# A change to a kernel

A Trainium2 kernel in Tile for eight cores. Each change is traced through the code before it is run; then its result is given, and at the end why.

## The inputs

From the reference program:

~~~python
kernel_name = 'mk_conv_seq_d1_conv_nchw256_22ac59'
~~~

The reference program's inputs, by name, type and shape, before any split over the cores:

~~~text
x: bfloat16 [8, 256, 56, 56]
L0_conv_xq_w: bfloat16 [512, 128]
L0_conv_xq_b: bfloat16 [512]
L0_conv_xk_w: bfloat16 [512, 128]
L0_conv_xk_b: bfloat16 [512]
L0_conv_xv_w: bfloat16 [512, 128]
L0_conv_xv_b: bfloat16 [512]
L0_conv_xp_w: bfloat16 [128, 512]
L0_conv_xp_b: bfloat16 [128]
L0_conv_rel_x: bfloat16 [4, 3136]
L0_conv_yq_w: bfloat16 [512, 128]
L0_conv_yq_b: bfloat16 [512]
L0_conv_yk_w: bfloat16 [512, 128]
L0_conv_yk_b: bfloat16 [512]
L0_conv_yv_w: bfloat16 [512, 128]
L0_conv_yv_b: bfloat16 [512]
L0_conv_yp_w: bfloat16 [128, 512]
L0_conv_yp_b: bfloat16 [128]
L0_conv_rel_y: bfloat16 [4, 3136]
L0_conv_cp_w: bfloat16 [256, 256]
L0_conv_cp_b: bfloat16 [256]
L0_conv_m1_w: bfloat16 [512, 256]
L0_conv_m1_b: bfloat16 [512]
L0_conv_m2_w: bfloat16 [256, 512]
L0_conv_m2_b: bfloat16 [256]
L0_conv_ls1: bfloat16 [256, 1, 1]
L0_conv_ls2: bfloat16 [256, 1, 1]
~~~

## The kernel

This version passes the check below. Lines that stand in the diff are not repeated here, as marked.

~~~python
from contextlib import ExitStack
from concourse import bass, mybir
from concourse.libnrt import get_dma_mask_from_physical, logical_to_physical_core_id, PhysicalAddress
BF = mybir.dt.bfloat16
F32 = mybir.dt.float32
I32 = mybir.dt.int32
AF = mybir.ActivationFunctionType
ALU = mybir.AluOpType
AX = mybir.AxisListType
ET = mybir.EngineType
L = 56
ROWS = (0, 4, 1, 5, 2, 6, 3, 7)
NP = L * L
NPAD = 64 * L
G = 7
RG = 8
C = RG * L
SCALE = 128 ** -0.5
S_LO = 4.3e-18
# ... lines 20 to 25 stand in the diff
    nc = tc.nc
    out = outs[0]
    P = "L0_conv_"
    w = {k[len(P):]: v for k, v in ins.items() if k.startswith(P)}
    x = ins["x"]
    with ExitStack() as es:
        cp = es.enter_context(tc.sbuf_pool(name="const", bufs=1))
        fb = es.enter_context(tc.sbuf_pool(name="exact", bufs=1))
        st = es.enter_context(tc.sbuf_pool(name="stage", bufs=2))
# ... lines 35 to 44 stand in the diff
            wts[b] = cp.tile([128, 4, 4, 128], BF, name=f"wts{b}")
            wq[b] = wts[b][:, 0, :, :]
            wk[b] = wts[b][:, 1, :, :]
            wv[b] = wts[b][:, 2, :, :]
            wpT[b] = wts[b][:, 3, :, :]
            relt[b] = cp.tile([128, 4, L], BF, name=f"rel{b}")
            xs[b] = cp.tile([128, NPAD], BF, name=f"xs{b}")
        brow = cp.tile([32, 128], BF, name="brow")
        qrow = cp.tile([8, 128], BF, name="qrow")
        ROW = {}
        bias_dmas = {"yq_b": (qrow[0:4, :], w["yq_b"][:].rearrange("(n p) -> n p", p=128)), "xq_b": (qrow[4:8, :], w["xq_b"][:].rearrange("(n p) -> n p", p=128))}
        r0 = 0
        for nm, n in (("yv_b", 4), ("xv_b", 4), ("yp_b", 1), ("xp_b", 1), ("cp_b", 2), ("m1_b", 4), ("m2_b", 2), ("ls1", 2), ("ls2", 2)):
            ROW[nm] = r0
            src = w[nm]
            src = src[:, 0, 0] if nm.startswith("ls") else src[:]
            bias_dmas[nm] = (brow[r0:r0 + n, :], src.rearrange("(n p) -> n p", p=128))
            r0 += n
        NB = r0
        def bload(eng, nm):
            o, s = bias_dmas[nm]
            eng.dma_start(out=o, in_=s)
        def wload(eng, t, nm):
            eng.dma_start(out=t[:], in_=w[nm][:, :].rearrange("(n d) c -> d n c", d=128))
        def xload(eng, b, lo, hi):
            h0 = 0 if b == "x" else 128
            eng.dma_start(out=xs[b][:, lo * L:hi * L], in_=x[0, h0:h0 + 128, lo:hi, :].rearrange("c h w -> c (h w)"))
        def relload(eng, b):
            for half in range(2):
                ap = bass.AP(tensor=w[f"rel_{b}"], offset=0, ap=[[1, L], [NP, 4], [1, L]])
                eng.dma_start(out=relt[b][half * 64:half * 64 + L, :, :], in_=ap)
        wload(nc.sync, wq["y"], "yq_w")
        wload(nc.scalar, wk["y"], "yk_w")
# ... lines 78 to 102 stand in the diff
        flip = cp.tile([128, 128], BF, name="flip")
        nc.gpsimd.memset(flip[:], 0.0)
        for lo in (0, 64):
            nc.gpsimd.affine_select(out=flip[:, lo:lo + 64], in_=flip[:, lo:lo + 64], compare_op=ALU.not_equal, fill=1.0, base=-55 - lo, pattern=[[1, 64]], channel_multiplier=1)
        nc.gpsimd.memset(xs["y"][:, NP:NPAD], 0.0)
        nc.gpsimd.memset(xs["x"][:, NP:NP + 64], 0.0)
        expB = {b: cp.tile([128, 4, L], BF, name=f"expB{b}") for b in ("y", "x")}
        nc.gpsimd.memset(expB["y"][:], 0.0)
        ones32 = cp.tile([128, 32], BF, name="ones32")
        nc.gpsimd.memset(ones32[:], 0.0)
        nc.gpsimd.memset(ones32[0:64, 0:16], 1.0)
        nc.gpsimd.memset(ones32[64:128, 16:32], 1.0)
        sel = cp.tile([128, 2, 2, 64], BF, name="sel")
        nc.gpsimd.memset(sel[:], 0.0)
        for lo in (0, 64):
            nc.gpsimd.affine_select(out=sel[lo:lo + 64], in_=sel[lo:lo + 64], compare_op=ALU.not_equal, fill=1.0, base=0, pattern=[[-32, 2], [-16, 2], [0, 64]], channel_multiplier=1)
        nc.gpsimd.memset(expB["x"][:], 0.0)
        ones1 = cp.tile([128, 1], BF, name="ones1")
# ... lines 121 to 126 stand in the diff
        }
        def xw(b, r):
            if b == "x":
                return xs["x"][:, r * L:r * L + 64]
            return xrows["y"][:, r, 0:64]
        bT = cp.tile([128, 32], F32, name="bT")
        bTb = cp.tile([128, 32], BF, name="bTb")
        qTb = cp.tile([128, 8], BF, name="qTb")
        def bcol(nm, i=0):
            return bT[:, ROW[nm] + i:ROW[nm] + i + 1]
        A, u, W2, pbv = {}, {}, {}, {}
        for b in ("y", "x"):
            A[b] = cp.tile([128, 4, 128], BF, name=f"A{b}")
# ... lines 140 to 297 stand in the diff
                for b in ("y", "x"):
                    gs = [g for bb, g in groups if bb == b]
                    if gs:
                        exact(b, gs)
# ... lines 302 to 311 stand in the diff
            lo, hi = gs[0] * RG, (gs[-1] + 1) * RG
            arows = a["x"][:].rearrange("c (r p) -> c r p", p=L) if b == "x" else a["y"][:].rearrange("c (p r) -> c r p", r=L)
            with tc.For_i(lo, hi) as i:
                xd = xrows[b][:, bass.ds(i, 1), 0:L]
                xr = fb.tile([128, L], BF, name="xr")
                XP = fb.tile([128, 4, 14], BF, name="fXP")
                Q = fb.tile([128, 4, L], BF, name="fQ")
                Y = fb.tile([128, 4, L], BF, name="fY")
                Lb = fb.tile([64, 4, L], F32, name="Lb")
                mx = fb.tile([64, 4], F32, name="mx")
                sm = fb.tile([64, 4], F32, name="sm")
                Pb = fb.tile([64, 4, L], BF, name="Pb")
                PT = fb.tile([64, 4, L], BF, name="PT")
# ... lines 325 to 335 stand in the diff
                nc.vector.tensor_reduce(out=mx[0:L], in_=Lb[0:L], op=ALU.max, axis=AX.X)
                nc.vector.tensor_tensor(out=Lb[0:L], in0=Lb[0:L], in1=mx[0:L].unsqueeze(2).broadcast_to([L, 4, L]), op=ALU.subtract)
                nc.scalar.activation(Lb[0:L], Lb[0:L], AF.Exp)
# ... lines 339 to 460 stand in the diff
~~~

## The check

Each version is built for the chip and then run in the instruction-level simulator with its race detector on. The run must end, and the outputs must be finite and agree with the reference within bounds. A version can fail by a data race, a semaphore race, a deadlock, NaN or inf, wrong values, a read of memory that it has not written, or a refusal by the build. The simulator fills memory that was never written with NaN and refuses most reads of bytes that still belong to an earlier tile. Tile gives a tile its slot at its first write; tiles of one tag take their slots in the order in which the code first writes them, while other ready work may be reordered; a deadlock over slots is found when the kernel is built.

## Change 1, to the kernel above

~~~diff
--- before.py
+++ after.py
@@ -20,6 +20,41 @@
 SAFE_HI = 2.0e16
 BIAS_HI = 20.0
 NWARM = 48
+PAIRS = 3
+SINGLES = 2
+GUARDS = ((0, 1, 2), (3, 4, 5, 6))
+PE_BCAST = (12, 13)
+ORDER = """
+Am:y/0/3 Ae:y/0/-1 pad:y0/0/-1 QA:0/0/4 qT/0/0 QA:1/0/1 qe/0/-1 Um:y/0/2 QB:0/0/3 pad:y1/0/-1 QC:0/0/0 Ue:y/0/-1 qa:0/1/-1 qa:1/0/-1 QC:1/0/2 QC:2/0/1
+qc:0/0/-1 qb:0/1/-1 qc:1/1/-1 QB:1/0/4 qb:1/0/-1 Bm:y/0/3 L:0/0/0 Be:y/0/-1 ex:0/0/-1 qc:2/0/-1 QA:2/0/4 QC:3/0/2 QB:2/0/3 qa:2/0/-1 QB:3/0/1
+qb:3/1/-1 E2:0/0/-1 L:1/0/0 ex:1/0/-1 E2:1/0/-1 qc:3/0/-1 qb:2/0/-1 Am:x/0/4 QB:4/0/2 QC:4/0/1 Ae:x/0/-1 qb:4/0/-1 QA:3/0/3 qa:3/0/-1 qc:4/0/-1
+L:2/0/0 ex:2/0/-1 QB:5/0/4 QA:4/0/2 QA:5/0/3 qb:5/0/-1 L:3/0/1 qa:5/0/-1 qa:4/1/-1 ex:3/0/-1 S:0/0/4 S:1/0/0 cl:0/0/-1 QC:5/0/2 cl:1/0/-1 E2:2/0/-1
+E2:3/0/-1 QB:6/0/3 qc:5/0/-1 ln:0/0/-1 rx:0/0/-1 L:4/0/1 ln:1/0/-1 qb:6/0/-1 QA:6/0/4 ex:4/0/-1 QC:6/0/0 QC:7/0/2 qc:6/0/-1 Um:x/0/3 qa:6/0/-1 L:5/0/1
+Ue:x/0/-1 qc:7/0/-1 rx:1/0/-1 QB:7/0/4 ex:5/0/-1 QC:8/0/0 qc:8/0/-1 qb:7/1/-1 QA:7/0/3 L:6/0/1 S:2/0/4 cl:2/0/-1 E2:4/0/-1 ex:6/0/-1 pad:x0/0/-1
+qa:7/1/-1 QC:9/0/2 qc:9/1/-1 Wm:y0/0/0 Wm:y1/0/1 ln:2/0/-1 QB:8/0/4 Wa:y0/0/-1 QB:9/0/3 Bm:x/0/2 en:0/1/-1 rx:2/0/-1 en:1/1/-1 Wa:y1/0/-1 Be:x/0/-1
+qb:9/0/-1 qb:8/0/-1 Wb:y1/0/-1 S:3/0/3 S:4/0/2 Wb:y0/0/-1 bT/0/4 cl:3/0/-1 ln:3/0/-1 V1:0/0/1 v1:0/0/-1 cl:4/0/-1 V0:0/0/0 E2:5/1/-1 L:7/0/2 v0:0/1/-1
+QA:8/0/3 ex:7/0/-1 QC:10/0/1 rx:3/0/-1 be/0/-1 V0:1/0/0 qc:10/0/-1 V1:1/0/2 ln:4/0/-1 PJ:0/0/4 qa:8/0/-1 v0:1/1/-1 Pm:y/0/3 rx:4/0/-1 E2:6/0/-1
+v1:1/0/-1 L:8/0/1 Pe:y/0/-1 XP:0/0/-1 QC:11/0/0 ex:8/0/-1 QA:9/0/3 QA:10/0/2 en:2/0/-1 qc:11/0/-1 V1:2/0/1 qa:9/0/-1 cols/0/-1 qa:10/0/-1 S:5/0/3
+S:6/0/0 pe:0/0/-1 v1:2/0/-1 V0:2/0/2 cl:6/0/-1 QA:11/0/4 cl:5/0/-1 QB:10/0/0 E2:7/1/-1 ln:6/0/-1 xb:0/0/-1 QB:11/0/3 v0:2/0/-1 PJ:1/0/1 XP:1/0/-1
+ln:5/0/-1 qa:11/1/-1 en:3/0/-1 PJ:2/0/4 rx:5/0/-1 XP:2/0/-1 pe:1/0/-1 rx:6/0/-1 qb:10/1/-1 E2:8/1/-1 V0:3/0/2 XP:3/0/-1 V1:3/0/1 qb:11/0/-1 v0:3/0/-1
+L:9/0/0 ex:9/0/-1 pe:2/0/-1 QA:12/0/3 v1:3/0/-1 QC:12/0/2 qa:12/1/-1 en:4/1/-1 S:7/0/4 L:10/0/0 ex:10/0/-1 qc:12/0/-1 V1:4/0/1 cl:7/0/-1 V0:4/0/2
+ln:7/0/-1 S:8/0/3 QC:13/0/0 v0:4/0/-1 PJ:3/0/4 E2:9/0/-1 v1:4/1/-1 cl:8/0/-1 rx:7/0/-1 ck:x/0/-1 XP:4/0/-1 qc:13/1/-1 en:5/0/-1 S:9/0/1 cl:9/0/-1
+ln:8/0/-1 L:11/0/2 ln:9/0/-1 en:6/0/-1 rx:8/0/-1 V0:5/0/1 E2:10/0/-1 ex:11/0/-1 Wm:x0/0/0 PJ:4/0/3 pe:3/0/-1 XP:5/0/-1 rx:9/0/-1 V1:5/0/2 v0:5/0/-1
+Wa:x0/0/-1 Wb:x0/1/-1 V1:6/0/0 S:10/0/4 v1:5/0/-1 pe:4/0/-1 cl:10/0/-1 V0:6/0/1 ck:y/0/-1 QB:12/0/3 v1:6/0/-1 Pm:x/0/4 Pe:x/0/-1 qb:12/0/-1 Wm:x1/0/2
+PJ:5/0/4 pad:x1/0/-1 v0:6/0/-1 en:7/0/-1 V1:7/0/0 V0:7/0/1 F1:0/0/-1 ln:10/0/-1 Wa:x1/0/-1 Wb:x1/1/-1 rx:10/0/-1 PJ:6/0/3 XP:6/0/-1 en:8/0/-1 L:12/0/2
+v1:7/0/-1 V0:8/0/0 pe:5/0/-1 v0:7/0/-1 V1:8/0/1 ex:12/0/-1 en:9/0/-1 E2:11/0/-1 PJ:7/0/4 XP:7/0/-1 pe:6/0/-1 v0:8/0/-1 v1:8/1/-1 E2:12/0/-1 V0:9/0/2
+v0:9/0/-1 S:11/0/3 cl:11/0/-1 pe:7/0/-1 V1:9/0/0 PJ:8/0/1 v1:9/0/-1 XP:8/1/-1 pe:8/0/-1 QA:13/0/3 F2:0/0/2 PJ:9/0/4 en:10/0/-1 qa:13/0/-1 ln:11/0/-1
+F3:0/0/-1 rx:11/0/-1 S:12/0/0 V1:10/0/1 V0:10/0/2 XP:9/0/-1 pe:9/0/-1 IF:0/0/-1 v1:10/0/-1 cl:12/0/-1 QB:13/0/3 v0:10/1/-1 CP:0/0/0 qb:13/1/-1
+L:13/0/1 xb:1/0/-1 ln:12/0/-1 ce:0/0/-1 CP:1/0/2 ce:1/0/-1 MA:0/0/0 rx:12/0/-1 ex:13/0/-1 gA:0/0/-1 MB:0/0/1 E2:13/1/-1 MB:1/0/2 xb:2/1/-1 nb:0/1/-1
+gB:0/0/-1 XP:10/1/-1 CP:2/0/0 gB:1/0/-1 xb:3/0/-1 M2:0/0/1 MA:1/0/2 ce:2/0/-1 MA:2/0/0 oe:0/0/-1 gA:1/0/-1 en:11/0/-1 S:13/0/4 V0:11/0/1 gA:2/0/-1
+nb:1/0/-1 sn:0/0/-1 v0:11/0/-1 R:12/0/2 en:12/0/-1 XP:11/0/-1 nb:2/0/-1 PJ:10/0/3 V1:11/0/0 V1:12/0/2 cl:13/0/-1 ln:13/0/-1 rx:13/0/-1 M2:1/0/1
+v1:11/1/-1 v1:12/1/-1 xb:4/0/-1 MB:2/0/0 PJ:11/0/4 oe:1/0/-1 gB:2/0/-1 pe:10/0/-1 pe:11/0/-1 sn:1/0/-1 R:13/0/2 en:13/0/-1 V0:12/0/1 v0:12/0/-1
+M2:2/0/0 XP:12/0/-1 F1:1/0/-1 V0:13/0/1 v0:13/1/-1 V1:13/0/2 PJ:12/0/3 pe:12/0/-1 v1:13/0/-1 F2:1/0/4 F3:1/0/-1 XP:13/0/-1 PJ:13/0/1 pe:13/0/-1
+st:0/0/-1 st:1/0/-1 IF:1/0/-1 oe:2/0/-1 CP:3/0/2 ce:3/0/-1 CP:4/0/1 MB:3/0/0 xb:5/0/-1 MA:3/0/2 nb:3/1/-1 ce:4/0/-1 MA:4/0/1 gB:3/0/-1 gA:3/0/-1
+gA:4/0/-1 M2:3/0/0 oe:3/0/-1 xb:6/0/-1 MB:4/0/2 nb:4/1/-1 CP:5/0/1 sn:2/0/-1 CP:6/0/0 ce:5/0/-1 nb:5/0/-1 gB:4/0/-1 M2:4/0/2 ce:6/0/-1 MA:5/0/1
+oe:4/0/-1 gA:5/0/-1 MB:5/0/0 gB:5/0/-1 nb:6/1/-1 MB:6/0/2 gB:6/0/-1 MA:6/0/1 gA:6/0/-1 M2:5/0/0 sn:3/0/-1 sn:4/0/-1 oe:5/0/-1 sn:5/0/-1 M2:6/0/2
+oe:6/0/-1 sn:6/0/-1 st:2/0/-1 st:3/0/-1 st:4/0/-1 st:5/0/-1 st:6/0/-1
+"""
 def input_shard_spec():
     return {"x": (("core_a", "core_b", "hbm"), None, None, None)}
 def kernel(tc, ins, outs):
@@ -35,10 +70,17 @@
         ps = es.enter_context(tc.psum_pool(name="ps", bufs=1))
         rp = es.enter_context(tc.sbuf_pool(name="recv", bufs=1))
         recv = [rp.tile([128, 7, 2, C], BF, name=f"recv{g}") for g in range(G)]
-        def one(dt=F32):
-            return ps.tile([128, 2048 // mybir.dt.size(dt)], dt, name="one", tag="one", bufs=2)
-        def big():
-            return ps.tile([128, 2, 512], F32, name="big", tag="big", bufs=3)
+        def one(slot, dt=F32):
+            n = 2048 // mybir.dt.size(dt)
+            if slot < PAIRS:
+                return ps.tile([128, 2 * n], dt, name="pair", tag=f"P{slot}", bufs=1)[:, 0:n]
+            return ps.tile([128, n], dt, name="sing", tag=f"S{slot}", bufs=1)[:]
+        def two(slot):
+            return ps.tile([128, 2, 512], F32, name="pair", tag=f"P{slot}", bufs=1)
+        fbn = [0]
+        def fone(dt=F32):
+            fbn[0] ^= 1
+            return one(PAIRS + fbn[0], dt)
         wq, wk, wv, wpT, relt, xs = {}, {}, {}, {}, {}, {}
         wts = {}
         for b in ("y", "x"):
@@ -78,25 +120,19 @@
         xload(nc.sync, "y", 0, 28)
         xload(nc.scalar, "y", 28, 56)
         bload(nc.sync, "yq_b")
+        relload(nc.sync, "y")
         bload(nc.sync, "xq_b")
-        relload(nc.sync, "y")
         nc.scalar.preload_act_table_set("natural_log_exp_and_others")
         wload(nc.sync, wv["y"], "yv_w")
-        for nm in ("yv_b", "xv_b", "yp_b", "xp_b", "cp_b", "m1_b", "m2_b", "ls1", "ls2"):
-            bload(nc.sync, nm)
         wload(nc.sync, wq["x"], "xq_w")
         wload(nc.sync, wk["x"], "xk_w")
-        nc.sync.dma_start_transpose(wpT["y"][:], w["yp_w"][:, :])
         xload(nc.sync, "x", 0, 56)
-        relload(nc.sync, "x")
-        wload(nc.sync, wv["x"], "xv_w")
         cpT = cp.tile([128, 2, 256], BF, name="cpT")
         m1T = cp.tile([128, 2, 512], BF, name="m1T")
         m2T = cp.tile([128, 4, 256], BF, name="m2T")
-        nc.sync.dma_start_transpose(wpT["x"][:], w["xp_w"][:, :])
-        nc.sync.dma_start_transpose(cpT[:], w["cp_w"][:, :])
-        nc.sync.dma_start_transpose(m1T[:], w["m1_w"][:, :])
-        nc.sync.dma_start_transpose(m2T[:], w["m2_w"][:, :])
+        nc.sync.dma_start_transpose(wpT["y"][:], w["yp_w"][:, :])
+        for nm in ("yv_b", "xv_b", "yp_b", "xp_b", "cp_b", "m1_b", "m2_b", "ls1", "ls2"):
+            bload(nc.sync, nm)
         ident = cp.tile([128, 128], BF, name="ident")
         nc.gpsimd.memset(ident[:], 0.0)
         nc.gpsimd.affine_select(out=ident[:], in_=ident[:], compare_op=ALU.not_equal, fill=1.0, base=0, pattern=[[-1, 128]], channel_multiplier=1)
@@ -121,6 +157,10 @@
         nc.gpsimd.memset(ones1[:], 1.0)
         vals = cp.tile([128, 4 * G + 2], F32, name="vals")
         nc.vector.memset(vals[:], 0.0)
+        XTf = {"x": cp.tile([128, 4 * G, 128], BF, name="XTfx"), "y": recv[4][:].rearrange("p a m c -> p (a m c)")[:, 0:4 * G * 128].rearrange("p (m c) -> p m c", c=128)}
+        padt = {b: recv[5 + i][:].rearrange("p a m c -> p (a m c)")[:, 0:NPAD].rearrange("c (r p) -> c r p", p=64) for i, b in enumerate(("y", "x"))}
+        for b in ("y", "x"):
+            nc.gpsimd.memset(padt[b][:, :, L:64], 0.0)
         xrows = {
             "x": xs["x"][:].rearrange("c (r p) -> c r p", p=L),
             "y": xs["y"][:].rearrange("c (p r) -> c r p", r=L),
@@ -140,158 +180,280 @@
             u[b] = cp.tile([128, 4], F32, name=f"u{b}")
             W2[b] = cp.tile([128, 4, 4, 128], BF, name=f"W2{b}")
             pbv[b] = cp.tile([128, 4], BF, name=f"pbv{b}")
-        def prep_qb():
-            pt = one(BF)
-            nc.tensor.transpose(pt[:, 0:8], qrow[:, :], ident[0:8, 0:8])
-            nc.vector.tensor_copy(qTb[:], pt[:, 0:8])
-        def prep_bias():
-            pt = one(BF)
-            nc.tensor.transpose(pt[:, 0:NB], brow[0:NB, :], ident[0:NB, 0:NB])
-            nc.vector.tensor_copy(bT[:, 0:NB], pt[:, 0:NB])
-            nc.vector.tensor_copy(bTb[:, 0:NB], pt[:, 0:NB])
-        def prep_A(b):
-            p0 = one()
+        tl, run = {}, {}
+        cur = {"tab": "E"}
+        BR = ("y", "x")
+        def table(nm):
+            if cur["tab"] != nm:
+                cur["tab"] = nm
+                nc.scalar.preload_act_table_set("natural_log_exp_and_others" if nm == "E" else "gelu_and_others")
+        def task(f):
+            run[f.__name__[2:]] = f
+            return f
+        @task
+        def t_qT(i, alt, sl):
+            tl["qT"] = one(sl, BF)
+            nc.tensor.transpose(tl["qT"][:, 0:8], qrow[:, :], ident[0:8, 0:8])
+        @task
+        def t_qe(i, alt, sl):
+            nc.vector.tensor_copy(qTb[:], tl["qT"][:, 0:8])
+        @task
+        def t_bT(i, alt, sl):
+            tl["bT"] = one(sl, BF)
+            nc.tensor.transpose(tl["bT"][:, 0:NB], brow[0:NB, :], ident[0:NB, 0:NB])
+        @task
+        def t_be(i, alt, sl):
+            nc.vector.tensor_copy(bT[:, 0:NB], tl["bT"][:, 0:NB])
+            nc.vector.tensor_copy(bTb[:, 0:NB], tl["bT"][:, 0:NB])
+        @task
+        def t_Am(b, alt, sl):
+            p = tl["A" + b] = one(sl)
             for n in range(4):
-                nc.tensor.matmul(p0[:, n * 128:(n + 1) * 128], wq[b][:, n, :], wk[b][:, n, :], start=True, stop=True)
-            nc.scalar.activation(A[b][:].rearrange("p n c -> p (n c)"), p0[:], AF.Copy, scale=SCALE)
-        def prep_u(b):
-            p1 = one()
+                nc.tensor.matmul(p[:, n * 128:(n + 1) * 128], wq[b][:, n, :], wk[b][:, n, :], start=True, stop=True)
+        @task
+        def t_Ae(b, alt, sl):
+            nc.scalar.activation(A[b][:].rearrange("p n c -> p (n c)"), tl["A" + b], AF.Copy, scale=SCALE)
+        @task
+        def t_Um(b, alt, sl):
+            p = tl["U" + b] = one(sl)
+            o = 0 if b == "y" else 4
             for n in range(4):
-                nc.tensor.matmul(p1[:, n:n + 1], wk[b][:, n, :], qTb[:, (0 if b == "y" else 4) + n:(0 if b == "y" else 4) + n + 1], start=True, stop=True)
-            nc.vector.tensor_scalar(u[b][:], p1[:, 0:4], SCALE, None, ALU.mult)
-        def prep_B(b):
-            p4 = one()
+                nc.tensor.matmul(p[:, n:n + 1], wk[b][:, n, :], qTb[:, o + n:o + n + 1], start=True, stop=True)
+        @task
+        def t_Ue(b, alt, sl):
+            nc.vector.tensor_scalar(u[b][:], tl["U" + b][:, 0:4], SCALE, None, ALU.mult)
+        @task
+        def t_Bm(b, alt, sl):
+            p = tl["B" + b] = one(sl)
             for lo in (0, 64):
-                nc.tensor.matmul(p4[lo:lo + 64, 0:4 * L], flip[lo:lo + L, lo:lo + 64], relt[b][lo:lo + L, :, :].rearrange("p a b -> p (a b)"), start=True, stop=True)
+                nc.tensor.matmul(p[lo:lo + 64, 0:4 * L], flip[lo:lo + L, lo:lo + 64], relt[b][lo:lo + L, :, :].rearrange("p a b -> p (a b)"), start=True, stop=True)
+        @task
+        def t_Be(b, alt, sl):
+            table("E")
             for lo in (0, 64):
-                nc.scalar.activation(expB[b][lo:lo + L, :, :].rearrange("p a b -> p (a b)"), p4[lo:lo + L, 0:4 * L], AF.Exp)
-        def prep_chk(b):
-            sq = st.tile([128, 4 * L], F32, name="lnS")
+                nc.scalar.activation(expB[b][lo:lo + L, :, :].rearrange("p a b -> p (a b)"), tl["B" + b][lo:lo + L, 0:4 * L], AF.Exp)
+        @task
+        def t_ck(b, alt, sl):
+            sq = st.tile([128, 4 * L], F32, name="Sc")
             rv = relt[b][0:L, :, :].rearrange("p a b -> p (a b)")
-            c = 4 * G + (0 if b == "y" else 1)
+            c = 0 if b == "y" else 1
             nc.vector.tensor_tensor(out=sq[0:L, :], in0=rv, in1=rv, op=ALU.mult)
             nc.vector.tensor_scalar(sq[0:L, :], sq[0:L, :], SAFE_HI / BIAS_HI ** 2, None, ALU.mult, ALU.max, accum_out=vals[0:L, c:c + 1])
-        def prep_W2(b, h):
-            p2 = big()
+        @task
+        def t_Wm(i, alt, sl):
+            b, h = i[0], int(i[1])
+            p = tl["W" + i] = two(sl)
             for n2 in range(2):
-                nc.tensor.matmul(p2[:, n2, :], wv[b][:, 2 * h + n2, :], wpT[b][:].rearrange("p k c -> p (k c)"), start=True, stop=True)
-            for n2 in range(2):
-                (nc.scalar.copy if n2 else nc.vector.tensor_copy)(W2[b][:, 2 * h + n2, :, :].rearrange("p k c -> p (k c)"), p2[:, n2, :])
-        def prep_pbv(b):
-            p3 = one()
+                nc.tensor.matmul(p[:, n2, :], wv[b][:, 2 * h + n2, :], wpT[b][:].rearrange("p k c -> p (k c)"), start=True, stop=True)
+        def wevac(i, n2, act):
+            b, h = i[0], int(i[1])
+            (nc.scalar.copy if act else nc.vector.tensor_copy)(W2[b][:, 2 * h + n2, :, :].rearrange("p k c -> p (k c)"), tl["W" + i][:, n2, :])
+        @task
+        def t_Wa(i, alt, sl):
+            wevac(i, 0, alt == 1)
+        @task
+        def t_Wb(i, alt, sl):
+            wevac(i, 1, alt == 0)
+        @task
+        def t_Pm(b, alt, sl):
+            p = tl["P" + b] = one(sl)
             for k in range(4):
-                nc.tensor.matmul(p3[:, 0:4], wpT[b][:, k, :], bTb[:, ROW[f"{b}v_b"]:ROW[f"{b}v_b"] + 4], start=(k == 0), stop=(k == 3))
-            nc.vector.tensor_scalar(pbv[b][:], p3[:, 0:4], bcol(f"{b}p_b"), None, ALU.add)
+                nc.tensor.matmul(p[:, 0:4], wpT[b][:, k, :], bTb[:, ROW[f"{b}v_b"]:ROW[f"{b}v_b"] + 4], start=(k == 0), stop=(k == 3))
+        @task
+        def t_Pe(b, alt, sl):
+            nc.vector.tensor_scalar(pbv[b][:], tl["P" + b][:, 0:4], bcol(f"{b}p_b"), None, ALU.add)
+        @task
+        def t_pad(i, alt, sl):
+            b, h = i[0], int(i[1])
+            e = nc.vector if alt == 1 else nc.gpsimd
+            g0, g1 = (0, 3) if h == 0 else (3, G)
+            for s in range(2):
+                dst = padt[b].rearrange("c (m s) p -> c m s p", s=2)[:, g0 * 4:g1 * 4, s, 0:L].rearrange("c (g q) p -> c g q p", q=4)
+                src = xrows[b][:, :, 0:L].rearrange("c (g s q) p -> c g s q p", s=2, q=4) if b == "y" else xs["x"][:, 0:NP].rearrange("c (g s q p) -> c g s q p", s=2, q=4, p=L)
+                e.tensor_copy(dst, src[:, g0:g1, s, :, :])
+            nc.sync.dma_start_transpose(XTf[b][:, g0 * 4:g1 * 4, :], padt[b].rearrange("c r p -> c (r p)")[:, g0 * 512:g1 * 512])
+            if i == "y1":
+                relload(nc.sync, "x")
+                wload(nc.sync, wv["x"], "xv_w")
+                nc.sync.dma_start_transpose(wpT["x"][:], w["xp_w"][:, :])
         cb = cp.tile([128, 2], F32, name="cb")
         b2 = cp.tile([128, 2], F32, name="b2")
-        def prep_cols():
+        @task
+        def t_cols(i, alt, sl):
             nc.gpsimd.tensor_tensor(out=cb[:], in0=bT[:, ROW["cp_b"]:ROW["cp_b"] + 2], in1=bT[:, ROW["ls1"]:ROW["ls1"] + 2], op=ALU.mult)
             nc.gpsimd.tensor_tensor(out=b2[:], in0=bT[:, ROW["m2_b"]:ROW["m2_b"] + 2], in1=bT[:, ROW["ls2"]:ROW["ls2"] + 2], op=ALU.mult)
         a = {b: cp.tile([128, NP], BF, name=f"a{b}") for b in ("y", "x")}
         seq = [("y", g) for g in range(G)] + [("x", g) for g in range(G)]
         T = len(seq)
-        Scs = {}
-        Qs, XTs, E2s, Rs, Ens, Ys, XPs = {}, {}, {}, {}, {}, {}, {}
-        def s_Q(t):
+        Scs, Qs, Es, E2s, Rs, Rbs, Ens, Ys, XPs = {}, {}, {}, {}, {}, {}, {}, {}, {}
+        def rows_of(t):
             b, g = seq[t]
-            Q = Qs[t] = st.tile([128, 4, C], BF, name="Q", bufs=3)
-            xr = xrows[b][:, g * RG:(g + 1) * RG, 0:L]
-            def mm(p, n):
-                nc.tensor.matmul(p.rearrange("c (r q) -> c r q", q=L), A[b][:, n, :], xr, start=True, stop=True)
-            p = one()
-            mm(p[:, 0:C], 0)
-            nc.scalar.activation(Q[:, 0, :], p[:, 0:C], AF.Identity, bias=u[b][:, 0:1])
-            p = big()
+            return b, xrows[b][:, g * RG:(g + 1) * RG, 0:L]
+        def getq(t):
+            if t not in Qs:
+                Qs[t] = st.tile([128, 4, C], BF, name="Q", bufs=3)
+            return Qs[t]
+        def qmm(p, t, n):
+            b, xr = rows_of(t)
+            nc.tensor.matmul(p.rearrange("c (r q) -> c r q", q=L), A[b][:, n, :], xr, start=True, stop=True)
+        def qev(t, n, p, act):
+            b = seq[t][0]
+            if act:
+                nc.scalar.activation(getq(t)[:, n, :], p, AF.Identity, bias=u[b][:, n:n + 1])
+            else:
+                nc.vector.tensor_scalar(getq(t)[:, n, :], p, u[b][:, n:n + 1], None, ALU.add)
+        @task
+        def t_QA(t, alt, sl):
+            p = tl[f"QA{t}"] = one(sl)
+            qmm(p[:, 0:C], t, 0)
+        @task
+        def t_qa(t, alt, sl):
+            qev(t, 0, tl[f"QA{t}"][:, 0:C], alt == 0)
+        @task
+        def t_QB(t, alt, sl):
+            p = tl[f"QB{t}"] = one(sl)
+            qmm(p[:, 0:C], t, 1)
+        @task
+        def t_qb(t, alt, sl):
+            qev(t, 1, tl[f"QB{t}"][:, 0:C], alt == 1)
+        @task
+        def t_QC(t, alt, sl):
+            p = tl[f"QC{t}"] = two(sl)
             for n2 in range(2):
-                mm(p[:, n2, 0:C], 2 + n2)
-            nc.vector.tensor_tensor(out=Q[:, 2:4, :], in0=p[:, :, 0:C], in1=u[b][:, 2:4].unsqueeze(2).broadcast_to([128, 2, C]), op=ALU.add)
-            p = big()
-            mm(p[:, 0, 0:C], 1)
-            nc.vector.tensor_scalar(Q[:, 1, :], p[:, 0, 0:C], u[b][:, 1:2], None, ALU.add)
-        def s_L(t):
+                qmm(p[:, n2, 0:C], t, 2 + n2)
+        @task
+        def t_qc(t, alt, sl):
+            p = tl[f"QC{t}"]
+            if alt == 1:
+                for n2 in range(2):
+                    qev(t, 2 + n2, p[:, n2, 0:C], True)
+            else:
+                nc.vector.tensor_tensor(out=getq(t)[:, 2:4, :], in0=p[:, :, 0:C], in1=u[seq[t][0]][:, 2:4].unsqueeze(2).broadcast_to([128, 2, C]), op=ALU.add)
+        @task
+        def t_L(t, alt, sl):
             b, g = seq[t]
-            Q = Qs.pop(t)
-            lp = big()
+            Q = Qs[t]
+            lp = tl[f"L{t}"] = two(sl)
             for r in ROWS:
                 lo, q = 64 * (r // 4), r % 4
                 oap = lp[lo:lo + 64, q // 2, (q % 2) * 224:(q % 2) * 224 + 224].rearrange("p (a i) -> p a i", a=4)
                 nc.tensor.matmul(oap, xw(b, g * RG + r), Q[:, :, r * L:(r + 1) * L], start=True, stop=True)
-            pt = one(BF)
-            for r in ROWS:
-                lo, q = 64 * (r // 4), r % 4
-                nc.tensor.transpose(pt[lo:lo + 64, q * 128:(q + 1) * 128], xw(b, g * RG + r), ident[:])
-            E = st.tile([128, 4, 4, L], BF, name="E")
-            E2 = E2s[t] = st.tile([128, 4, 4, L], BF, name="E2", bufs=4)
-            XT = XTs[t] = st.tile([128, 4, 128], BF, name="XT", bufs=5)
-            nc.scalar.activation(E[:].rearrange("p (a q) n i -> p a (q n i)", a=2), lp[:, :, 0:448], AF.Exp)
-            nc.vector.tensor_copy(XT[:].rearrange("p a b -> p (a b)"), pt[:, 0:512])
-            nc.gpsimd.tensor_tensor(out=E2[:], in0=E[:], in1=expB[b][:, None, :, :].broadcast_to([128, 4, 4, L]), op=ALU.mult)
-        def s_X(t):
-            b, g = seq[t]
+        @task
+        def t_ex(t, alt, sl):
+            table("E")
+            E = Es[t] = st.tile([128, 4, 4, L], BF, name="E")
+            nc.scalar.activation(E[:].rearrange("p (a q) n i -> p a (q n i)", a=2), tl[f"L{t}"][:, :, 0:448], AF.Exp)
+        @task
+        def t_E2(t, alt, sl):
+            E2 = E2s[t] = st.tile([128, 4, 4, L], BF, name="E2", bufs=5)
+            (nc.vector if alt == 1 else nc.gpsimd).tensor_tensor(out=E2[:], in0=Es[t][:], in1=expB[seq[t][0]][:, None, :, :].broadcast_to([128, 4, 4, L]), op=ALU.mult)
+        @task
+        def t_XP(t, alt, sl):
+            b, xr = rows_of(t)
             XP = XPs[t] = st.tile([128, RG, 4, 14], BF, name="XP", bufs=2)
-            nc.gpsimd.tensor_tensor(out=XP[:], in0=xrows[b][:, g * RG:(g + 1) * RG, 0:L].rearrange("c r (n i) -> c r n i", n=4), in1=pbv[b][:, None, :, None].broadcast_to([128, RG, 4, 14]), op=ALU.add)
-        def s_S(t):
+            (nc.vector if alt == 1 else nc.gpsimd).tensor_tensor(out=XP[:], in0=xr.rearrange("c r (n i) -> c r n i", n=4), in1=pbv[b][:, None, :, None].broadcast_to([128, RG, 4, 14]), op=ALU.add)
+        @task
+        def t_S(t, alt, sl):
             Ef = E2s[t][:].rearrange("p r a i -> p (r a i)")
-            sp = one()
+            sp = tl[f"S{t}"] = one(sl)
             for q in range(4):
                 nc.tensor.matmul(sp[32 * q:32 * q + 32, 0:224], ones32[:], Ef[:, q * 224:(q + 1) * 224], start=True, stop=True, tile_position=(0, 32 * q))
-            Sc = st.tile([128, 224], F32, name="Sc")
-            Scs[t] = Sc
-            nc.vector.tensor_scalar(Sc[:], sp[:, 0:224], S_LO, None, ALU.max, ALU.max, accum_out=vals[:, 2 * t:2 * t + 1])
-        def s_N(t):
-            Sc = Scs.pop(t)
-            lnS = st.tile([128, 224], F32, name="lnS")
-            R = Rs[t] = st.tile([128, 224], BF, name="R", bufs=3)
-            nc.scalar.activation(lnS[:], Sc[:], AF.Ln)
-            nc.scalar.activation(R[:], lnS[:], AF.Exp, scale=-1.0, accum_out=vals[:, 2 * t + 1:2 * t + 2])
-        def s_R(t):
-            R = Rs.pop(t)
-            E2 = E2s.pop(t)
-            rb = big()
+        @task
+        def t_cl(t, alt, sl):
+            Sc = Scs[t] = st.tile([128, 224], F32, name="Sc")
+            nc.vector.tensor_scalar(Sc[:], tl[f"S{t}"][:, 0:224], S_LO, None, ALU.max, ALU.max, accum_out=vals[:, 2 * t + 2:2 * t + 3])
+        @task
+        def t_ln(t, alt, sl):
+            table("E")
+            nc.scalar.activation(Scs[t][:], Scs[t][:], AF.Ln)
+        @task
+        def t_rx(t, alt, sl):
+            table("E")
+            R = Rs[t] = st.tile([128, 224], BF, name="R", bufs=2)
+            nc.scalar.activation(R[:], Scs[t][:], AF.Exp, scale=-1.0, accum_out=vals[:, 2 * t + 3:2 * t + 4])
+            if t not in PE_BCAST:
+                bounce = nc.dram_tensor(f"rows{t}", [2, 896], BF)
+                Rb = Rbs[t] = st.tile([128, 896], BF, name="Rb", bufs=3)
+                for s in range(2):
+                    nc.sync.dma_start(out=bounce[s, :].rearrange("(q f) -> q f", q=4), in_=R[16 * s:128:32, :])
+                for s in range(2):
+                    nc.sync.dma_start(out=Rb[64 * s:64 * s + 64, :], in_=bounce[s:s + 1, :].broadcast_to([64, 896]))
+            if t == 0:
+                nc.sync.dma_start_transpose(cpT[:], w["cp_w"][:, :])
+            if t == 1:
+                nc.sync.dma_start_transpose(m1T[:], w["m1_w"][:, :])
+                nc.sync.dma_start_transpose(m2T[:], w["m2_w"][:, :])
+        @task
+        def t_R(t, alt, sl):
+            R = Rs[t]
+            rb = tl[f"R{t}"] = two(sl)
             for v in range(2):
                 for h in range(2):
                     nc.tensor.matmul(rb[:, h, v * 224:(v + 1) * 224], sel[64 * h:64 * h + 64, v, :, :].rearrange("p a b -> p (a b)"), R[64 * h:64 * h + 64, :], start=True, stop=True)
+        @task
+        def t_en(t, alt, sl):
             En = Ens[t] = st.tile([128, 4, 4, L], BF, name="En")
-            nc.vector.tensor_tensor(out=En[:].rearrange("p (a q) n i -> p a (q n i)", a=2), in0=rb[:, :, 0:448], in1=E2[:].rearrange("p (a q) n i -> p a (q n i)", a=2), op=ALU.mult)
-        def s_V(t):
-            XT, En = XTs.pop(t), Ens.pop(t)
-            Y = Ys[t] = st.tile([128, RG, 4, L], BF, name="Y")
-            for hh in range(2):
-                yp = big()
-                for q2 in range(2):
-                    q = 2 * hh + q2
-                    for s in range(2):
-                        lo = 64 * s
-                        nc.tensor.matmul(yp[:, s, q2 * 224:(q2 + 1) * 224], XT[lo:lo + 64, q, :], En[lo:lo + 64, q, :, :].rearrange("p n i -> p (n i)"), start=True, stop=True)
-                nc.scalar.copy(Y[:].rearrange("c (s q) n i -> c s (q n i)", s=2)[:, :, hh * 448:hh * 448 + 448], yp[:, :, 0:448])
-        def proj(b, Y):
-            op = one()
-            opv = op[:, 0:C].rearrange("c (r q) -> c r q", q=L)
-            for n in range(4):
-                for k in range(4):
-                    nc.tensor.matmul(opv[:, :, n * 14:(n + 1) * 14], W2[b][:, n, k, :], Y[:, :, n, k::4], start=(k == 0), stop=(k == 3))
-            return opv
+            if t in PE_BCAST:
+                nc.vector.tensor_tensor(out=En[:].rearrange("p (a q) n i -> p a (q n i)", a=2), in0=tl[f"R{t}"][:, :, 0:448], in1=E2s[t][:].rearrange("p (a q) n i -> p a (q n i)", a=2), op=ALU.mult)
+            else:
+                (nc.gpsimd if alt == 1 else nc.vector).tensor_tensor(out=En[:].rearrange("p q n i -> p (q n i)"), in0=E2s[t][:].rearrange("p q n i -> p (q n i)"), in1=Rbs[t][:], op=ALU.mult)
+        def vmm(t, hh, sl):
+            b, g = seq[t]
+            yp = tl[f"V{hh}{t}"] = two(sl)
+            for q2 in range(2):
+                q = 2 * hh + q2
+                for s in range(2):
+                    lo = 64 * s
+                    nc.tensor.matmul(yp[:, s, q2 * 224:(q2 + 1) * 224], XTf[b][lo:lo + 64, g * 4 + q, :], Ens[t][lo:lo + 64, q, :, :].rearrange("p n i -> p (n i)"), start=True, stop=True)
+        def vev(t, hh, alt):
+            if t not in Ys:
+                Ys[t] = st.tile([128, RG, 4, L], BF, name="Y")
+            (nc.vector.tensor_copy if alt == 1 else nc.scalar.copy)(Ys[t][:].rearrange("c (s q) n i -> c s (q n i)", s=2)[:, :, hh * 448:hh * 448 + 448], tl[f"V{hh}{t}"][:, :, 0:448])
+        @task
+        def t_V0(t, alt, sl):
+            vmm(t, 0, sl)
+        @task
+        def t_V1(t, alt, sl):
+            vmm(t, 1, sl)
+        @task
+        def t_v0(t, alt, sl):
+            vev(t, 0, alt)
+        @task
+        def t_v1(t, alt, sl):
+            vev(t, 1, alt)
         def aview(b, g):
             if b == "x":
                 return a["x"][:].rearrange("c (r p) -> c r p", p=L)[:, g * RG:(g + 1) * RG, :]
             return a["y"][:].rearrange("c (p r) -> c r p", r=L)[:, g * RG:(g + 1) * RG, :]
-        def s_P(t):
+        @task
+        def t_PJ(t, alt, sl):
+            b = seq[t][0]
+            opv = tl[f"PJ{t}"] = one(sl)[:, 0:C].rearrange("c (r q) -> c r q", q=L)
+            for n in range(4):
+                for k in range(4):
+                    nc.tensor.matmul(opv[:, :, n * 14:(n + 1) * 14], W2[b][:, n, k, :], Ys[t][:, :, n, k::4], start=(k == 0), stop=(k == 3))
+        @task
+        def t_pe(t, alt, sl):
             b, g = seq[t]
-            opv = proj(b, Ys.pop(t))
-            XP = XPs.pop(t)
-            nc.vector.tensor_tensor(out=aview(b, g), in0=opv, in1=XP[:].rearrange("c r n i -> c r (n i)"), op=ALU.add)
-        def flag(lo, hi):
-            n = hi - lo
-            okv = st.tile([128, n], F32, name="okv", bufs=1)
-            okc = st.tile([128, 1], F32, name="okc", bufs=1)
-            okb = st.tile([128, 1], BF, name="okb", bufs=1)
-            nok = st.tile([1, 1], I32, name="nok", bufs=1)
+            nc.vector.tensor_tensor(out=aview(b, g), in0=tl[f"PJ{t}"], in1=XPs[t][:].rearrange("c r n i -> c r (n i)"), op=ALU.add)
+        noks = {}
+        @task
+        def t_F1(i, alt, sl):
+            lo = 0 if i == 0 else 2 + 2 * (G + GUARDS[i][0])
+            hi = 2 + 2 * (G + GUARDS[i][-1] + 1)
+            okv = st.tile([128, hi - lo], F32, name=f"okv{i}", bufs=1)
+            okc = st.tile([128, 1], F32, name=f"okc{i}", bufs=1)
+            okb = tl[f"okb{i}"] = st.tile([128, 1], BF, name=f"okb{i}", bufs=1)
             nc.vector.tensor_scalar(okv[:], vals[:, lo:hi], SAFE_HI, None, ALU.is_lt, ALU.min, accum_out=okc[:])
             nc.vector.tensor_copy(okb[:], okc[:])
-            pf = one()
-            nc.tensor.matmul(pf[0:1, 0:1], okb[:], ones1[:], start=True, stop=True)
-            nc.vector.tensor_copy(nok[:], pf[0:1, 0:1])
-            return nok
+        @task
+        def t_F2(i, alt, sl):
+            tl[f"F{i}"] = one(sl)
+            nc.tensor.matmul(tl[f"F{i}"][0:1, 0:1], tl[f"okb{i}"][:], ones1[:], start=True, stop=True)
+        @task
+        def t_F3(i, alt, sl):
+            noks[i] = st.tile([1, 1], I32, name=f"nok{i}", bufs=1)
+            nc.vector.tensor_copy(noks[i][:], tl[f"F{i}"][0:1, 0:1])
         def guard(nok, groups):
             v = nc.values_load(nok[0:1, 0:1], engines=(ET.PE, ET.Activation, ET.DVE, ET.Pool, ET.SP), min_val=0, max_val=128)
             with tc.If(v < 128):
@@ -302,10 +464,10 @@
         def exact(b, gs):
             bT56 = fb.tile([64, 4, L], BF, name="bT56")
             bN = fb.tile([64, 4, L], F32, name="bN")
-            p = one()
+            p = fone()
             nc.tensor.matmul(p[0:64, 0:4 * L], flip[0:L, 0:64], relt[b][0:L, :, :].rearrange("p a b -> p (a b)"), start=True, stop=True)
             nc.vector.tensor_copy(bT56[:].rearrange("p a b -> p (a b)"), p[0:64, 0:4 * L])
-            p = one()
+            p = fone()
             for n in range(4):
                 nc.tensor.matmul(p[0:L, n * L:(n + 1) * L], bT56[0:L, n, :], ident[0:L, 0:L], start=True, stop=True)
             nc.vector.tensor_copy(bN[0:L, :, :].rearrange("p a b -> p (a b)"), p[0:L, 0:4 * L])
@@ -325,11 +487,11 @@
                 xt = fb.tile([64, 128], BF, name="xt")
                 nc.vector.tensor_copy(xr[:].unsqueeze(1), xd)
                 nc.vector.tensor_tensor(out=XP[:], in0=xr[:].rearrange("c (n i) -> c n i", n=4), in1=pbv[b][:].unsqueeze(2).broadcast_to([128, 4, 14]), op=ALU.add)
-                p = one()
+                p = fone()
                 for n in range(4):
                     nc.tensor.matmul(p[:, n * L:(n + 1) * L], A[b][:, n, :], xr[:], start=True, stop=True)
                 nc.vector.tensor_tensor(out=Q[:], in0=p[:, 0:4 * L].rearrange("c (n q) -> c n q", n=4), in1=u[b][:].unsqueeze(2).broadcast_to([128, 4, L]), op=ALU.add)
-                p = one()
+                p = fone()
                 for n in range(4):
                     nc.tensor.matmul(p[0:L, n * L:(n + 1) * L], Q[:, n, :], xr[:], start=True, stop=True)
                 nc.vector.tensor_tensor(out=Lb[0:L], in0=p[0:L, 0:4 * L].rearrange("p (a b) -> p a b", a=4), in1=bN[0:L], op=ALU.add)
@@ -339,122 +501,124 @@
                 nc.vector.tensor_reduce(out=sm[0:L], in_=Lb[0:L], op=ALU.add, axis=AX.X)
                 nc.vector.reciprocal(sm[0:L], sm[0:L])
                 nc.vector.tensor_tensor(out=Pb[0:L], in0=Lb[0:L], in1=sm[0:L].unsqueeze(2).broadcast_to([L, 4, L]), op=ALU.mult)
-                p = one(BF)
+                p = fone(BF)
                 for n in range(4):
                     nc.tensor.transpose(p[0:L, n * L:(n + 1) * L], Pb[0:L, n, :], ident[0:L, 0:L])
                 nc.tensor.transpose(p[0:L, 256:384], xr[:], ident[:])
                 nc.vector.tensor_copy(PT[0:L].rearrange("p a b -> p (a b)"), p[0:L, 0:4 * L])
                 nc.vector.tensor_copy(xt[0:L], p[0:L, 256:384])
-                p = one()
+                p = fone()
                 nc.tensor.matmul(p[:, 0:4 * L], xt[0:L, :], PT[0:L].rearrange("p a b -> p (a b)"), start=True, stop=True)
                 nc.vector.tensor_copy(Y[:].rearrange("c n i -> c (n i)"), p[:, 0:4 * L])
-                p = one()
+                p = fone()
                 for n in range(4):
                     for k in range(4):
                         nc.tensor.matmul(p[:, n * 14:(n + 1) * 14], W2[b][:, n, k, :], Y[:, n, k::4], start=(k == 0), stop=(k == 3))
                 nc.vector.tensor_tensor(out=arows[:, bass.ds(i, 1), :], in0=p[:, 0:L].unsqueeze(1), in1=XP[:].rearrange("c n i -> c (n i)").unsqueeze(1), op=ALU.add)
         outv = out[:, :, :, :].rearrange("b (m p) h w -> p b m (h w)", p=128)
-        nets, nbs, hids = {}, {}, {}
-        def m_cp(g):
-            sl = slice(g * C, (g + 1) * C)
-            net = nets[g] = st.tile([128, 2, C], BF, name="net", bufs=2)
-            xb = st.tile([128, 2, C], BF, name="xb", bufs=2)
-            nb = nbs[g] = st.tile([128, 2, C], BF, name="nb", bufs=2)
+        nets, xbs, nbs, hids, os_ = {}, {}, {}, {}, {}
+        def addcol(o, i_, col, alt):
             for m in range(2):
-                nc.gpsimd.tensor_tensor(out=xb[:, m, :], in0=xs["x" if m == 0 else "y"][:, sl], in1=cb[:, m:m + 1].broadcast_to([128, C]), op=ALU.add)
-            p = big()
+                if alt == 1:
+                    nc.vector.tensor_scalar(o[:, m, :], i_[m], col[:, m:m + 1], None, ALU.add)
+                else:
+                    nc.gpsimd.tensor_tensor(out=o[:, m, :], in0=i_[m], in1=col[:, m:m + 1].broadcast_to([128, C]), op=ALU.add)
+        @task
+        def t_xb(g, alt, sl):
+            xbs[g] = st.tile([128, 2, C], BF, name="xb", bufs=2)
+            addcol(xbs[g], [xs[b][:, g * C:(g + 1) * C] for b in ("x", "y")], cb, alt)
+        @task
+        def t_CP(g, alt, sl):
+            p = tl[f"CP{g}"] = two(sl)
             for m in range(2):
                 for k, b in enumerate(("x", "y")):
-                    nc.tensor.matmul(p[:, m, 0:C], cpT[:, k, m * 128:(m + 1) * 128], a[b][:, sl], start=(k == 0), stop=(k == 1))
+                    nc.tensor.matmul(p[:, m, 0:C], cpT[:, k, m * 128:(m + 1) * 128], a[b][:, g * C:(g + 1) * C], start=(k == 0), stop=(k == 1))
+        @task
+        def t_ce(g, alt, sl):
+            net = nets[g] = st.tile([128, 2, C], BF, name="net", bufs=2)
             for m in range(2):
-                nc.vector.scalar_tensor_tensor(net[:, m, :], p[:, m, 0:C], bcol("ls1", m), xb[:, m, :], ALU.mult, ALU.add)
-            for m in range(2):
-                nc.gpsimd.tensor_tensor(out=nb[:, m, :], in0=net[:, m, :], in1=b2[:, m:m + 1].broadcast_to([128, C]), op=ALU.add)
-        def m_1(g):
-            net = nets.pop(g)
-            hid = hids[g] = st.tile([128, 4, C], BF, name="hid")
-            for h in range(2):
-                p = big()
-                for m2 in range(2):
-                    m = 2 * h + m2
-                    for k in range(2):
-                        nc.tensor.matmul(p[:, m2, 0:C], m1T[:, k, m * 128:(m + 1) * 128], net[:, k, :], start=(k == 0), stop=(k == 1))
-                for m2 in range(2):
-                    m = 2 * h + m2
-                    nc.scalar.activation(hid[:, m, :], p[:, m2, 0:C], AF.Gelu, bias=bcol("m1_b", m))
-        def m_2(g, tcc):
-            sl = slice(g * C, (g + 1) * C)
-            nb, hid = nbs.pop(g), hids.pop(g)
-            o = st.tile([128, 2, C], BF, name="o")
-            p = big()
+                nc.vector.scalar_tensor_tensor(net[:, m, :], tl[f"CP{g}"][:, m, 0:C], bcol("ls1", m), xbs[g][:, m, :], ALU.mult, ALU.add)
+        @task
+        def t_nb(g, alt, sl):
+            nbs[g] = st.tile([128, 2, C], BF, name="nb", bufs=2)
+            addcol(nbs[g], [nets[g][:, m, :] for m in range(2)], b2, alt)
+        def m1mm(g, h, sl):
+            p = tl[f"M{h}{g}"] = two(sl)
+            for m2 in range(2):
+                m = 2 * h + m2
+                for k in range(2):
+                    nc.tensor.matmul(p[:, m2, 0:C], m1T[:, k, m * 128:(m + 1) * 128], nets[g][:, k, :], start=(k == 0), stop=(k == 1))
+        def m1ev(g, h):
+            table("G")
+            if g not in hids:
+                hids[g] = wts[BR[g % 2]][:].rearrange("p a n c -> p (a n c)")[:, 0:4 * C].rearrange("p (m c) -> p m c", m=4)
+            for m2 in range(2):
+                m = 2 * h + m2
+                nc.scalar.activation(hids[g][:, m, :], tl[f"M{h}{g}"][:, m2, 0:C], AF.Gelu, bias=bcol("m1_b", m))
+        @task
+        def t_MA(g, alt, sl):
+            m1mm(g, 0, sl)
+        @task
+        def t_MB(g, alt, sl):
+            m1mm(g, 1, sl)
+        @task
+        def t_gA(g, alt, sl):
+            m1ev(g, 0)
+        @task
+        def t_gB(g, alt, sl):
+            m1ev(g, 1)
+        @task
+        def t_M2(g, alt, sl):
+            p = tl[f"M2{g}"] = two(sl)
             for m in range(2):
                 for k in range(4):
-                    nc.tensor.matmul(p[:, m, 0:C], m2T[:, k, m * 128:(m + 1) * 128], hid[:, k, :], start=(k == 0), stop=(k == 3))
+                    nc.tensor.matmul(p[:, m, 0:C], m2T[:, k, m * 128:(m + 1) * 128], hids[g][:, k, :], start=(k == 0), stop=(k == 3))
+        @task
+        def t_oe(g, alt, sl):
+            o = os_[g] = st.tile([128, 2, C], BF, name="o")
             for m in range(2):
-                nc.vector.scalar_tensor_tensor(o[:, m, :], p[:, m, 0:C], bcol("ls2", m), nb[:, m, :], ALU.mult, ALU.add)
-            for arm in tc.SwitchCoreId([ET.Pool, ET.SP]):
+                nc.vector.scalar_tensor_tensor(o[:, m, :], tl[f"M2{g}"][:, m, 0:C], bcol("ls2", m), nbs[g][:, m, :], ALU.mult, ALU.add)
+        def arms(engines):
+            for arm in tc.SwitchCoreId(engines):
                 r = arm.logical % 8
                 base = arm.logical - r
-                phys = [logical_to_physical_core_id(base + k, arm.node_id_4) for k in range(8)]
+                yield arm, r, [logical_to_physical_core_id(base + k, arm.node_id_4) for k in range(8)]
+        @task
+        def t_sn(g, alt, sl):
+            tcc = cur["tcc"]
+            for arm, r, phys in arms([ET.Pool, ET.SP]):
                 if r == 0:
-                    nc.sync.dma_start(out=outv[:, 0, :, sl], in_=o[:])
-                    n = sum(bin(get_dma_mask_from_physical(phys[k], phys[0])).count("1") for k in range(1, 8))
+                    nc.sync.dma_start(out=outv[:, 0, :, g * C:(g + 1) * C], in_=os_[g][:])
                     if g == 0:
                         tcc.wait_entry_barrier(synchronizes=[])
+                else:
+                    pa = PhysicalAddress.from_phys(phys[0], node_id=arm.node_id_4)
+                    tcc.remote_dma(recv[g][:, r - 1, :, :], os_[g][:], remote_sem=tcc.sems[g], pid=pa.pnc, routing_id=pa.rid, dma_engine_mask=get_dma_mask_from_physical(phys[r], phys[0]))
+        @task
+        def t_st(g, alt, sl):
+            tcc = cur["tcc"]
+            cols = slice(g * C, (g + 1) * C)
+            for arm, r, phys in arms([ET.Pool, ET.SP]):
+                if r == 0:
+                    n = sum(bin(get_dma_mask_from_physical(phys[k], phys[0])).count("1") for k in range(1, 8))
                     tcc.wait_inc(tcc.sems[g], n, acquire=[recv[g][:]])
                     for m in range(2):
-                        nc.sync.dma_start(out=outv[:, 1:8, m, sl], in_=recv[g][:, :, m, :])
-                else:
-                    pa = PhysicalAddress.from_phys(phys[0], node_id=arm.node_id_4)
-                    tcc.remote_dma(recv[g][:, r - 1, :, :], o[:], remote_sem=tcc.sems[g], pid=pa.pnc, routing_id=pa.rid, dma_engine_mask=get_dma_mask_from_physical(phys[r], phys[0]))
-        post = {
-            0: [lambda: prep_W2("y", 0), lambda: prep_chk("y")],
-            1: [lambda: prep_W2("y", 1), prep_bias, lambda: prep_pbv("y")],
-            2: [lambda: prep_A("x"), lambda: prep_u("x")],
-            3: [prep_cols],
-            4: [lambda: prep_B("x"), lambda: prep_chk("x")],
-            5: [lambda: prep_W2("x", 0)],
-            6: [lambda: prep_W2("x", 1)],
-            7: [lambda: prep_pbv("x")],
-        }
-        ok = lambda t: 0 <= t < T
+                        nc.sync.dma_start(out=outv[:, 1:8, m, cols], in_=recv[g][:, :, m, :])
         with ExitStack() as es2:
-            es2.enter_context(tc.manual_schedule(engines={ET.PE, ET.DVE, ET.Activation, ET.Pool}))
-            wrm = big()
+            es2.enter_context(tc.manual_schedule(engines={ET.PE, ET.DVE, ET.Activation, ET.Pool, ET.SP}))
+            @task
+            def t_IF(i, alt, sl):
+                table("E")
+                groups = [("x", g) for g in GUARDS[i]]
+                if i == 0:
+                    groups = [("y", g) for g in range(G)] + groups
+                guard(noks[i], groups)
+                if i == 0:
+                    cur["tcc"] = es2.enter_context(tc.collective(replica_groups=[list(range(8))], shared_outs=[t[:] for t in recv], sems=G))
+            wrm = two(0)
             for i in range(NWARM):
                 nc.tensor.matmul(wrm[:, i % 2, 0:128], ident[:], ident[:], start=True, stop=True)
-            prep_A("y")
-            prep_qb()
-            prep_u("y")
-            s_Q(0)
-            prep_B("y")
-            s_Q(1)
-            for t in range(T + 5):
-                if ok(t):
-                    s_L(t)
-                if ok(t - 1):
-                    s_S(t - 1)
-                if ok(t - 3):
-                    s_V(t - 3)
-                    s_X(t - 3)
-                if ok(t - 2):
-                    s_R(t - 2)
-                if ok(t - 4):
-                    s_P(t - 4)
-                if ok(t + 2):
-                    s_Q(t + 2)
-                if ok(t - 1):
-                    s_N(t - 1)
-                for f in post.get(t, ()):
-                    f()
-            guard(flag(0, 4 * G + 2), seq)
-            tcc = es2.enter_context(tc.collective(replica_groups=[list(range(8))], shared_outs=[t[:] for t in recv], sems=G))
-            nc.scalar.preload_act_table_set("gelu_and_others")
-            m_cp(0)
-            for g in range(G):
-                if g + 1 < G:
-                    m_cp(g + 1)
-                m_1(g)
-                if g >= 1:
-                    m_2(g - 1, tcc)
-            m_2(G - 1, tcc)
+            for tok in ORDER.split():
+                nm, alt, sl = tok.split("/")
+                kind, _, idx = nm.partition(":")
+                run[kind](int(idx) if idx.isdigit() else idx, int(alt), int(sl))
~~~

### Trace

1. Inventory in diff order.
 - Constants: PAIRS, SINGLES, GUARDS, PE_BCAST and ORDER, a token list that replaces the loop.
 - PSUM: tags P0-P2 (two banks each) and S3/S4 (one bank each), all `bufs=1`.
 - Loads: most x-branch and MLP loads move into tasks; bias loads move later.
 - `XTf` and `padt`: XTf["y"] lies in recv[4], padt in recv[5] and recv[6]; `vals` is reindexed.
 - Stage functions become tasks. `rx` gains a DRAM bounce into Rb; `hids` aliases `wts`; Sc also serves `ck`.
 - Exact path: `fone` alternates S3/S4.
 - Tail: two guards, sends (`sn`) split from receives (`st`), and SP joins the manual schedule.

2. PSUM space is 3×2 + 2 = 8 banks, all of PSUM. `one(slot)` in a pair returns `[:, 0:n]`, 2048 bytes, one bank. With BF the pair is 2×1024×2 = 4096 bytes, still two banks.

3. With `bufs=1`, does any token write a slot before the last reader of its previous tile?
 - P0: qT→qe, QC:0→qc:0, L:0→ex:0, L:1→ex:1, L:2→ex:2, S:1→cl:1, QC:6→qc:6, QC:8→qc:8, Wm:y0→Wb:y0, V0:0→v0:0. Middle: QB:10→qb:10 before L:9. End: M2:2→oe:2 before MB:3→gB:3, then M2:3→oe:3, CP:6→ce:6, MB:5→gB:5, M2:5.
 - P1: QA:1→qa:1, QC:2→qc:2, QB:3→qb:3, QC:4→qc:4, then L:3 to L:6 with their ex. Middle: S:9→cl:9, V0:5→v0:5. End: V0:13→v0:13, PJ:13→pe:13, CP:4→ce:4, MA:4→gA:4, CP:5→ce:5, MA:5→gA:5, MA:6.
 - P2: Um:y→Ue:y, QC:1→qc:1, QC:3→qc:3, QB:4→qb:4. Middle: Bm:x→Be:x before S:4. End: R:12→en:12, V1:12→v1:12, R:13→en:13, V1:13→v1:13, MB:4→gB:4, M2:4→oe:4, MB:6→gB:6, M2:6.
 - S3: Am:y→Ae, QB:0→qb:0, Bm:y→Be, QB:2→qb:2; end QA:13→qa:13, QB:13→qb:13, PJ:10→pe:10, PJ:12→pe:12.
 - S4: QA:0→qa:0, QB:1→qb:1; end PJ:9→pe:9, S:13→cl:13, PJ:11→pe:11, F2:1→F3:1.
 Each reader precedes the next writer.

4. Do the guards collide with S3/S4? At IF:0 the pending tiles are S:12 (P0), V1:10 (P1) and V0:10 (P2); QA:13 and PJ:9 were already read. At IF:1, PJ:12 and F2:1 were read. Both single slots are free.

5. SBUF rings, each with first writer and last reader.
 - Q (3): at qc:8 tiles 6, 7, 8 are live since L:5 is issued; at qc:13 tiles 11, 12, 13.
 - E (2): ex:6 follows E2:4. E2 (5): E2:6 leaves 2-6 live, and en:2 precedes E2:7.
 - Rb (3): rx:4 holds 2, 3, 4; en:2 and en:3 precede rx:5.
 - XP (2): XP:2 follows pe:0, XP:5 follows pe:3. Y (2): v1:12 follows PJ:10.
 - En (2): V0:11 and V1:11 precede en:13. net, xb, nb and o (2): ce:2 follows MA:0, MB:0 and nb:0; oe:4 follows sn:2; oe:6 follows sn:4.

6. The Sc ring is tighter: `cl:8 rx:7 ck:x … cl:9 … rx:8`. With two slots, tile 8 is live and ck's is finished. Strict rotation would give cl:9 the slot of tile 8, but slots come from a free pool, so cl:9 gets the finished ck slot. No cycle follows.

7. Are values produced before use? Ae:y precedes QA:0; Ue:y precedes qa:0; be precedes Pm:y and cols; Pe:y precedes XP:0; Pe:x precedes XP:7; Wb:y0 and Wb:y1 precede PJ:0; Wb:x1 precedes PJ:7. pad:y1 issues the x loads before Bm:x, Wm:x0 and Pm:x; rx:0 and rx:1 issue cpT, m1T and m2T before CP:0. Be:x precedes E2:7.

8. Does the DMA transpose keep the old XT layout? `dst` block m = 4g+q, half s receives row 8g+4s+q. The transpose puts column m*128+64s+p at partition 64s+p of block m, so `XTf[b][lo:lo + 64, g * 4 + q, :]` is row 4s+q of group g, as ROWS lays out L. Columns 56-63 are zeroed by the padt memset. Shapes are [128,1536] to 12 blocks and [128,2048] to 16: two-byte data, SBUF destination, SP queue. The Trainium skill warns that two transposing streams corrupt each other; every printed transpose is on nc.sync, so there is one stream.

9. The bounce: S puts half s of block q on rows 32q+16s onward; `R[16 * s:128:32, :]` picks four rows, giving `bounce[s]` as (q f), 4×224 = 896. Rb[64s:64s+64] broadcasts it, and En multiplies in (q n i) order, matching E2. The DRAM write and read share the SP queue, which per the Trainium skill does not order them; a completion wait is required. Both name the same `bounce` tensor, and generating waits from accesses is the builder's work. Whether it follows a tensor from nc.dram_tensor is not shown by a printed line, so this remains the open risk.

10. Is recv still in use when peers write it? The last V of y (V0:6, V1:6) and pad:x1 precede IF:0, where the collective is entered with `shared_outs=[t[:] for t in recv]`. Sizes: 3584 elements against 7×2×448 = 6272. Later V tasks read XTf["x"], a const tile. Nothing after entry touches an alias.

11. `hids` holds 1792 of the 2048 elements of wts. Pm:x and Wm:x1 precede gB:1; M2:0 precedes gB:2 and gA:2, M2:1 precedes gB:3, M2:4 precedes gA:6. The exact path reads A, u, W2 and pbv; its printed lines read no projection weights.

12. Guards: F1:0 covers vals 0..22 (ck columns and t=0..9) after rx:9 and ck:y; F1:1 covers 22..30 after rx:13. pe:9 precedes IF:0 and pe:13 precedes IF:1. CP:0-2 follow IF:0 and CP:3 follows IF:1. `table` selects E before each ln, rx, ex and guard, G before gelu.

13. Receives: st:0 waits on sems[0] for `n` increments. Peers send at sn:0 without waiting on any core-0 st, and core 0 reaches the entry barrier at sn:0 first. Each semaphore has one wait, so no cycle or double match appears.

14. Space per partition: XTfx 7168, Rb 5376 and one more E2 1792 are added, 14336 in all; XT 5120, lnS 1792, hid 7168 and one R 448 go, 14528. Growth is about nil. GpSimd operands (pad, E2, XP, en, addcol) are all SBUF.

15. Weighing: no certain fault appears. The riskiest new access is the Rb load from `bounce`, closed by `in_=bounce[s:s + 1, :]` naming the tensor just written, provided DRAM dependencies are followed. If they are not, a data race is the likely failure; next comes a deadlock in the Sc ring. The forecast is a pass.

Verdict before the run: it passes the check (chance of passing: 75 in 100).

### Result

The version passed the check.

## Why change 1 passed

A near version deadlocked:

~~~text
concourse.bass_interp.DeadlockException: Deadlock detected!
Tile o_3847 (needed by I-3848, InstTensorScalarPtr from kernel.py::580) is waiting for a slot of tag 'o' (without tag= or offset=, a tile's tag is its name) of pool 'stage' (bufs=2); all of that tag's slots are held by o_3293, o_3349.
Tile pair_3862 (needed by I-3863, InstMatmult from kernel.py::550) is waiting for a slot of tag 'P2' of pool 'ps' (bufs=1); all of that tag's slots are held by pair_3830.
If the tiles on a line above must be live at the same time, raise bufs= for their tag or give some of them another tag.
[cut]
~~~

From that version to this one:

~~~diff
--- before.py
+++ after.py
@@ -587,6 +587,7 @@
         def t_sn(g, alt, sl):
             tcc = cur["tcc"]
-            for arm, r, phys in arms([ET.Pool]):
+            for arm, r, phys in arms([ET.Pool, ET.SP]):
                 if r == 0:
+                    nc.sync.dma_start(out=outv[:, 0, :, g * C:(g + 1) * C], in_=os_[g][:])
                     if g == 0:
                         tcc.wait_entry_barrier(synchronizes=[])
@@ -600,5 +601,4 @@
             for arm, r, phys in arms([ET.Pool, ET.SP]):
                 if r == 0:
-                    nc.sync.dma_start(out=outv[:, 0, :, cols], in_=os_[g][:])
                     n = sum(bin(get_dma_mask_from_physical(phys[k], phys[0])).count("1") for k in range(1, 8))
                     tcc.wait_inc(tcc.sems[g], n, acquire=[recv[g][:]])
~~~

The place most easily broken is the ring of `o` in `t_oe`: seven tiles go through two slots (pool `stage`, `bufs=2`), while ORDER puts `st:2` to `st:6` after `sn:6`. A slot is free again only when the last access to its tile has finished, here that of its last reader. In this version every reader of `os_[g]` is in `t_sn`: peers use `tcc.remote_dma`, core 0 uses `nc.sync.dma_start(out=outv[:, 0, :, g * C:(g + 1) * C], in_=os_[g][:])`. `sn:2` precedes `oe:4`, `sn:3` precedes `oe:5`, `sn:4` precedes `oe:6`.

The near version had that DMA in `t_st`. Tiles 0 and 1 were still released, since `st:0` and `st:1` precede `oe:2`. Tiles 2 and 3 then waited for `st:2` and `st:3`, behind later `sn` and `oe` tasks in the manual order. The message shows this: `o_3847` waits while `o_3293` and `o_3349` hold both slots. Line 580, seven lines above `def t_sn` at 587, is the write in `t_oe`, and by ORDER the first such write left without a slot is `oe:4`, against the tiles of `oe:2` and `oe:3`. The `P2` line follows: `oe:4` is the reader of `M2:4` (`pair_3830`), and the next task on slot 2 is `MB:6` (`pair_3862`, line 550 in `m1mm`), which cannot get the bank pair.

The deciding rule is the message's slot rule together with the printed ORDER.

The trace in hindsight. The forecast was right. Step 5 decided it with "oe:4 follows sn:2; oe:6 follows sn:4"; `sn:3` before `oe:5` was left unstated, as was the DMA that makes `sn` the last reader.

Step 13 is false in "st:0 waits on sems[0] for `n` increments" and "Each semaphore has one wait": `tcc.wait_inc` only declares the count, and the two later DMAs that read `recv[g]` wait.

The counts in steps 2, 8, 10, 11, 12 and 14 recompute as given. The pass settles, for build and simulator, the `bounce` order left open in step 9 and the `Sc` ring of step 6. Chip behaviour: not run.

To carry over. When a store is moved between a send task and a receive task under a manual order, check that the last reader of each ring tile is ordered before the first write of the tile that needs its slot, through the middle and final trips as well as the first two.
